# Scratch output of the layer-1 duplicate count in a two-layer GNN kernel with hand-written semaphores

A Trainium2 kernel in raw Bass, reviewed for correctness before it was run.

## The reference

~~~python
import numpy as np
import jax
import jax.numpy as jnp
def _softmax(x, axis=-1):
    return jax.nn.softmax(x, axis=axis)
def _gelu(x):
    return jax.nn.gelu(x, approximate=True)
def _silu(x):
    return jax.nn.silu(x)
def _sigmoid(x):
    return jax.nn.sigmoid(x)
def _layernorm(x, axis=-1, eps=1e-05):
    m = jnp.mean(x, axis=axis, keepdims=True)
    v = jnp.var(x, axis=axis, keepdims=True)
    return (x - m) / jnp.sqrt(v + eps)
def _scatter_add(tgt, idx, src, axis=0):
    return tgt.at[idx].add(src)
def _segment_sum(src, seg, n):
    return jax.ops.segment_sum(src, seg, n)
kernel_name = 'mk_gnn_preln_d2_gnn_r64_58d3a8'
def setup_inputs(seed: int=0):
    np.random.seed(seed)
    _w = jnp.asarray
    def _rec_inputs():
        import jax
        import jax.numpy as jnp
        _gk = jax.random.key(seed)
        x = -0.0005121 + 1.001 * jax.random.normal(jax.random.fold_in(_gk, 1), (100000, 32), jnp.float32)
        src = jax.random.randint(jax.random.fold_in(_gk, 2), (50000,), 0, 100000, jnp.int32)
        dst = jnp.minimum((100000 * jax.random.uniform(jax.random.fold_in(_gk, 3), (50000,)) ** 2.0).astype(jnp.int32), 99999)
        _o = jnp.argsort(dst, stable=True)
        src = src[_o]
        dst = dst[_o]
        edge_attr_3 = 0.000549083 + 1.00031 * jax.random.normal(jax.random.fold_in(_gk, 12), (50000, 3), jnp.float32)
        edge_attr_32 = -9.77346e-05 + 0.999888 * jax.random.normal(jax.random.fold_in(_gk, 13), (50000, 32), jnp.float32)
        edge_attr_5 = -0.000325185 + 1.00005 * jax.random.normal(jax.random.fold_in(_gk, 14), (50000, 5), jnp.float32)
        edge_weight1 = 0.000452788 + 0.999756 * jax.random.normal(jax.random.fold_in(_gk, 16), (50000, 1), jnp.float32)
        return (x, src, dst, edge_attr_3, edge_attr_32, edge_attr_5, edge_weight1)
    x, src, dst, edge_attr_3, edge_attr_32, edge_attr_5, edge_weight1 = _rec_inputs()
    def _L0_gnn_setup():
        import jax, jax.numpy as jnp
        import numpy as np
        import math
        M = 8
        COMBOS = [(0, 0, 0), (0, 1, 1), (1, 0, 1), (1, 1, 0), (1, 1, 1), (2, 1, 1)]
        def _cg_coeff(j1, m1, j2, m2, j3, m3):
            if m3 != m1 + m2:
                return 0.0
            f = math.factorial
            vmin = max(0, j2 - j3 - m1, j1 + m2 - j3)
            vmax = min(j1 + j2 - j3, j1 - m1, j2 + m2)
            pref = (2 * j3 + 1) * f(j3 + j1 - j2) * f(j3 - j1 + j2) * f(j1 + j2 - j3) / f(j1 + j2 + j3 + 1)
            pref *= f(j3 + m3) * f(j3 - m3) * f(j1 - m1) * f(j1 + m1) * f(j2 - m2) * f(j2 + m2)
            s = 0.0
            for v in range(vmin, vmax + 1):
                s += (-1) ** v / (f(v) * f(j1 + j2 - j3 - v) * f(j1 - m1 - v) * f(j2 + m2 - v) * f(j3 - j2 + m1 + v) * f(j3 - j1 - m2 + v))
            return math.sqrt(pref) * s
        def _su2_cg(l1, l2, l3):
            C = np.zeros((2 * l1 + 1, 2 * l2 + 1, 2 * l3 + 1), dtype=np.complex128)
            for m1 in range(-l1, l1 + 1):
                for m2 in range(-l2, l2 + 1):
                    m3 = m1 + m2
                    if -l3 <= m3 <= l3:
                        C[m1 + l1, m2 + l2, m3 + l3] = _cg_coeff(l1, m1, l2, m2, l3, m3)
            return C
        def _qmat(l):
            q = np.zeros((2 * l + 1, 2 * l + 1), dtype=np.complex128)
            for m in range(-l, 0):
                q[l + m, l + abs(m)] = 1 / np.sqrt(2)
                q[l + m, l - abs(m)] = -1j / np.sqrt(2)
            q[l, l] = 1.0
            for m in range(1, l + 1):
                q[l + m, l + abs(m)] = (-1) ** m / np.sqrt(2)
                q[l + m, l - abs(m)] = 1j * (-1) ** m / np.sqrt(2)
            return (-1j) ** l * q
        def _so3_cg(l1, l2, l3):
            C = np.einsum('ij,kl,mn,ikn->jlm', _qmat(l1), _qmat(l2), np.conj(_qmat(l3)).T, _su2_cg(l1, l2, l3))
            assert np.abs(C.imag).max() < 1e-06
            C = C.real
            return C / np.linalg.norm(C)
        CG = {c: jnp.asarray(_so3_cg(*c), dtype=jnp.float32) for c in COMBOS}
        N, E = (100000, 25000)
        ks = jax.random.split(jax.random.key(seed), 6)
        return {'node_irreps': jax.random.normal(ks[0], (N, 4 * M), jnp.float32), 'edge_index': jax.random.randint(ks[1], (2, E), 0, N, dtype=jnp.int32), 'sh0': jax.random.normal(ks[2], (E, 1), jnp.float32), 'sh1': jax.random.normal(ks[3], (E, 3), jnp.float32), 'sh2': jax.random.normal(ks[4], (E, 5), jnp.float32), 'W': jax.random.normal(ks[5], (len(COMBOS), M, M), jnp.float32)}
    _L0_gnn_all = _L0_gnn_setup()
    _L0_gnn_in = {k: v for k, v in _L0_gnn_all.items() if k in ('W',)}
    del _L0_gnn_all
    def _L1_gnn_setup():
        import jax, jax.numpy as jnp
        import numpy as np
        N_NODES = 50000
        N_EDGES = 25000
        D_FEAT = 32
        key = jax.random.key(seed)
        k1, k2, k3, k4 = jax.random.split(key, 4)
        node_feat = jax.random.normal(k1, (N_NODES, D_FEAT), dtype=jnp.float32)
        edge_feat = jax.random.normal(k2, (N_EDGES, D_FEAT), dtype=jnp.float32)
        eps = jnp.zeros((1,), dtype=jnp.float32)
        src = jax.random.randint(k3, (N_EDGES,), 0, N_NODES, dtype=jnp.int64)
        dst = jax.random.randint(k4, (N_EDGES,), 0, N_NODES, dtype=jnp.int64)
        return {'node_feat': node_feat, 'edge_feat': edge_feat, 'eps': eps, 'src': src, 'dst': dst}
    _L1_gnn_all = _L1_gnn_setup()
    _L1_gnn_in = {k: v for k, v in _L1_gnn_all.items() if k in ('eps',)}
    del _L1_gnn_all
    return {'x': x, 'src': src, 'dst': dst, 'edge_attr_3': edge_attr_3, 'edge_attr_32': edge_attr_32, 'edge_attr_5': edge_attr_5, 'edge_weight1': edge_weight1, 'L0_gnn_W': _L0_gnn_in['W'], 'L1_gnn_eps': _L1_gnn_in['eps']}
def reference(x, src, dst, edge_attr_3, edge_attr_32, edge_attr_5, edge_weight1, L0_gnn_W, L1_gnn_eps):
    import jax
    import jax.numpy as jnp
    def _L0_gnn_ref(node_irreps, edge_index, sh0, sh1, sh2, W):
        import jax, jax.numpy as jnp
        import numpy as np
        import math
        M = 8
        COMBOS = [(0, 0, 0), (0, 1, 1), (1, 0, 1), (1, 1, 0), (1, 1, 1), (2, 1, 1)]
        def _cg_coeff(j1, m1, j2, m2, j3, m3):
            if m3 != m1 + m2:
                return 0.0
            f = math.factorial
            vmin = max(0, j2 - j3 - m1, j1 + m2 - j3)
            vmax = min(j1 + j2 - j3, j1 - m1, j2 + m2)
            pref = (2 * j3 + 1) * f(j3 + j1 - j2) * f(j3 - j1 + j2) * f(j1 + j2 - j3) / f(j1 + j2 + j3 + 1)
            pref *= f(j3 + m3) * f(j3 - m3) * f(j1 - m1) * f(j1 + m1) * f(j2 - m2) * f(j2 + m2)
            s = 0.0
            for v in range(vmin, vmax + 1):
                s += (-1) ** v / (f(v) * f(j1 + j2 - j3 - v) * f(j1 - m1 - v) * f(j2 + m2 - v) * f(j3 - j2 + m1 + v) * f(j3 - j1 - m2 + v))
            return math.sqrt(pref) * s
        def _su2_cg(l1, l2, l3):
            C = np.zeros((2 * l1 + 1, 2 * l2 + 1, 2 * l3 + 1), dtype=np.complex128)
            for m1 in range(-l1, l1 + 1):
                for m2 in range(-l2, l2 + 1):
                    m3 = m1 + m2
                    if -l3 <= m3 <= l3:
                        C[m1 + l1, m2 + l2, m3 + l3] = _cg_coeff(l1, m1, l2, m2, l3, m3)
            return C
        def _qmat(l):
            q = np.zeros((2 * l + 1, 2 * l + 1), dtype=np.complex128)
            for m in range(-l, 0):
                q[l + m, l + abs(m)] = 1 / np.sqrt(2)
                q[l + m, l - abs(m)] = -1j / np.sqrt(2)
            q[l, l] = 1.0
            for m in range(1, l + 1):
                q[l + m, l + abs(m)] = (-1) ** m / np.sqrt(2)
                q[l + m, l - abs(m)] = 1j * (-1) ** m / np.sqrt(2)
            return (-1j) ** l * q
        def _so3_cg(l1, l2, l3):
            C = np.einsum('ij,kl,mn,ikn->jlm', _qmat(l1), _qmat(l2), np.conj(_qmat(l3)).T, _su2_cg(l1, l2, l3))
            assert np.abs(C.imag).max() < 1e-06
            C = C.real
            return C / np.linalg.norm(C)
        CG = {c: jnp.asarray(_so3_cg(*c), dtype=jnp.float32) for c in COMBOS}
        N, E = (node_irreps.shape[0], edge_index.shape[1])
        src = node_irreps[edge_index[0]]
        feats = {0: src[:, :M][:, :, None], 1: src[:, M:].reshape(E, M, 3)}
        sh = {0: sh0, 1: sh1, 2: sh2}
        msg = {0: jnp.zeros((E, M, 1), node_irreps.dtype), 1: jnp.zeros((E, M, 3), node_irreps.dtype)}
        for idx, (le, ln, lo) in enumerate(COMBOS):
            base = jnp.einsum('ijk,ei,emj->emk', CG[le, ln, lo], sh[le], feats[ln])
            msg[lo] = msg[lo] + jnp.einsum('io,eik->eok', W[idx], base)
        tgt = edge_index[1]
        agg0 = jax.ops.segment_sum(msg[0].reshape(E, M), tgt, num_segments=N)
        agg1 = jax.ops.segment_sum(msg[1].reshape(E, 3 * M), tgt, num_segments=N)
        return jnp.concatenate([agg0, agg1], axis=1)
    def _L1_gnn_ref(node_feat, edge_feat, eps, src, dst):
        import jax, jax.numpy as jnp
        import numpy as np
        N_NODES = 50000
        N_EDGES = 25000
        D_FEAT = 32
        m = jax.nn.relu(node_feat[src] + edge_feat)
        neigh = jax.ops.segment_sum(m, dst, num_segments=node_feat.shape[0])
        return (1.0 + eps[0]) * node_feat + neigh
    edge_index = jnp.stack([src, dst])
    h = jnp.maximum(_layernorm(x, axis=-1), 0.0)
    x = x + _L0_gnn_ref(h, edge_index, edge_weight1, edge_attr_3, edge_attr_5, L0_gnn_W)
    h = jnp.maximum(_layernorm(x, axis=-1), 0.0)
    x = x + _L1_gnn_ref(h, edge_attr_32, L1_gnn_eps, src, dst)
    return x
_drawn_inputs = setup_inputs
def setup_inputs(seed=0):
    import zlib
    import numpy as np
    out = dict(_drawn_inputs(seed))
    spreads = {}
    factors = {}
    for name, (base, spread) in spreads.items():
        noise = np.random.default_rng([zlib.crc32(name.encode()), seed]).standard_normal(out[name].shape)
        drawn = base * np.exp(spread * noise) if base else spread * noise
        out[name] = jnp.asarray(drawn.astype(out[name].dtype))
    for name, factor in factors.items():
        out[name] = (out[name] * factor).astype(out[name].dtype)
    return out
~~~

## The kernel before

This version failed with a data race:

~~~text
RaceCondition: Single-core race (core 0)
WRITE(junk) without proper synchronization with prior op WRITE(junk) which is DVE instruction #22, but this WRITE is only synchronized with DVE instructions through #21.
Prior Instruction I-1868 : DVE TensorScalarPtr wait:S[l1_dstT_ready]>=1 out=[dt.float32@junk_set:[[256, 128], [1, 128]], dt.float32@earlier_n_set:[[2, 128], [1, 1]]] in=[dt.float32@dstT0_set:[[512, 128], [1, 128]], dt.float32@dst_all_set:[[392, 128], [1, 1]], dt.float32@earlier_set:[[384, 128], [1, 128]]] op0=AluOpType.is_equal reverse0=False op1=AluOpType.mult reverse1=False apply_transpose=False is_tensor_scalar_addr=False is_scalar_tensor_tensor=True is_tensor_tensor_scan=False negate_second_output=False  update:S[l1_earlier_ready]++1
Current Instruction I-1869 : DVE TensorScalarPtr out=[dt.float32@junk_set:[[256, 128], [1, 256]], dt.float32@earlier_n_set+1:[[2, 128], [1, 1]]] in=[dt.float32@dstT0_set:[[512, 128], [1, 256]], dt.float32@dst_all_set+1:[[392, 128], [1, 1]], dt.float32@earlier_set+128:[[384, 128], [1, 256]]] op0=AluOpType.is_equal reverse0=False op1=AluOpType.mult reverse1=False apply_transpose=False is_tensor_scalar_addr=False is_scalar_tensor_tensor=True is_tensor_tensor_scan=False negate_second_output=False  update:S[l1_earlier_ready]++1
~~~

~~~python
import math
from contextlib import ExitStack
import numpy as np
import concourse.bass as bass
import concourse.mybir as mybir
P = 128
NODES, FEAT, EDGES = 100000, 32, 50000
MULT = 8
SPH = 9
EPS_LN = 1e-5
PAIRS_PER_CHUNK = 7
CHUNK = 2 * PAIRS_PER_CHUNK
CHUNKS_PER_BODY = 2
BODY = CHUNK * CHUNKS_PER_BODY
BODY_PAIRS = BODY // 2
BODIES = -(-EDGES // (P * BODY))
TILES = BODIES * BODY
PAIRS = TILES // 2
SPARE = NODES
PAD_DST = NODES + 2 * P
DENSE_ROWS = 56
DENSE_STEPS = 2 * -(-(PAD_DST + 1) // (2 * P * DENSE_ROWS))
ROWS_PER_PART = DENSE_STEPS * DENSE_ROWS
TABLE = P * ROWS_PER_PART
AHEAD = {1: 2, 2: 6}
COMBOS = [(0, 0, 0), (0, 1, 1), (1, 0, 1), (1, 1, 0), (1, 1, 1), (2, 1, 1)]
def clebsch_gordan():
    f = math.factorial
    def coefficient(j1, m1, j2, m2, j3, m3):
        if m3 != m1 + m2:
            return 0.0
        low = max(0, j2 - j3 - m1, j1 + m2 - j3)
        high = min(j1 + j2 - j3, j1 - m1, j2 + m2)
        pref = (2 * j3 + 1) * f(j3 + j1 - j2) * f(j3 - j1 + j2) * f(j1 + j2 - j3) / f(j1 + j2 + j3 + 1)
        pref *= f(j3 + m3) * f(j3 - m3) * f(j1 - m1) * f(j1 + m1) * f(j2 - m2) * f(j2 + m2)
        s = 0.0
        for v in range(low, high + 1):
            s += (-1) ** v / (f(v) * f(j1 + j2 - j3 - v) * f(j1 - m1 - v) * f(j2 + m2 - v)
                              * f(j3 - j2 + m1 + v) * f(j3 - j1 - m2 + v))
        return math.sqrt(pref) * s
    def su2(l1, l2, l3):
        c = np.zeros((2 * l1 + 1, 2 * l2 + 1, 2 * l3 + 1), dtype=np.complex128)
        for m1 in range(-l1, l1 + 1):
            for m2 in range(-l2, l2 + 1):
                if -l3 <= m1 + m2 <= l3:
                    c[m1 + l1, m2 + l2, m1 + m2 + l3] = coefficient(l1, m1, l2, m2, l3, m1 + m2)
        return c
    def real_basis(l):
        q = np.zeros((2 * l + 1, 2 * l + 1), dtype=np.complex128)
        for m in range(-l, 0):
            q[l + m, l + abs(m)] = 1 / np.sqrt(2)
            q[l + m, l - abs(m)] = -1j / np.sqrt(2)
        q[l, l] = 1.0
        for m in range(1, l + 1):
            q[l + m, l + abs(m)] = (-1) ** m / np.sqrt(2)
            q[l + m, l - abs(m)] = 1j * (-1) ** m / np.sqrt(2)
        return (-1j) ** l * q
    out = {}
    for l1, l2, l3 in COMBOS:
        c = np.einsum("ij,kl,mn,ikn->jlm", real_basis(l1), real_basis(l2),
                      np.conj(real_basis(l3)).T, su2(l1, l2, l3)).real
        out[l1, l2, l3] = (c / np.linalg.norm(c)).astype(np.float32)
    return out
def channel(f):
    return (0, f, 0) if f < MULT else (1, (f - MULT) // 3, (f - MULT) % 3)
def cg_table():
    cg = clebsch_gordan()
    sph = [(0, 0)] + [(1, i) for i in range(3)] + [(2, i) for i in range(5)]
    table = np.zeros((FEAT, FEAT, SPH), np.float32)
    for fi in range(FEAT):
        ln, _, j = channel(fi)
        for fo in range(FEAT):
            lo, _, k = channel(fo)
            for s, (le, i) in enumerate(sph):
                if (le, ln, lo) in cg:
                    table[fi, fo, s] = cg[le, ln, lo][i, j, k]
    return table.reshape(FEAT, FEAT * SPH)
W_BLOCKS = [(0, 3), (1, 1), (2, 4), (5, 5)]
def build(nc, x, src, dst, sh, edge_feat, cg, w_rows, eps, x1, out):
    fp32, i32 = mybir.dt.float32, mybir.dt.int32
    ALU, ACT, AX = mybir.AluOpType, mybir.ActivationFunctionType, mybir.AxisListType
    OUTS = FEAT * SPH
    ds = bass.ds
    with ExitStack() as ctx:
        def sb(name, shape, dt=fp32):
            return ctx.enter_context(nc.sbuf_tensor(name, shape, dt))
        def ps(name, shape):
            return ctx.enter_context(nc.psum_tensor(name, shape, fp32))
        def sem(name):
            return ctx.enter_context(nc.semaphore(name))
        sh_all = sb("sh_all", [P, TILES * SPH])
        edge_all = sb("edge_all", [P, TILES * FEAT])
        dst_int = sb("dst_int", [P, TILES], i32)
        dst_all = sb("dst_all", [P, TILES])
        off_spare = sb("off_spare", [P, TILES])
        row_all = sb("row_all", [P, TILES], i32)
        fetched = sb("fetched", [P, TILES * FEAT])
        ident = sb("ident", [P, P])
        earlier = sb("earlier", [P, 3 * P])
        spare_int = sb("spare_int", [P, 2], i32)
        spare = sb("spare", [P, 2])
        cg_sb = sb("cg_sb", [2 * FEAT, OUTS])
        w_sb = sb("w_sb", [2 * FEAT, len(W_BLOCKS) * MULT])
        mix = sb("mix", [2 * FEAT, OUTS])
        ln_eps = sb("ln_eps", [P, 1])
        gin_scale = sb("gin_scale", [P, 1])
        src_ring = sb("src_ring", [P, BODY], i32)
        gather_ring = sb("gather_ring", [P, BODY, FEAT])
        dst_ring = sb("dst_ring", [P, BODY])
        row_ring = sb("row_ring", [P, BODY], i32)
        sum_ring = sb("sum_ring", [P, BODY, FEAT])
        h_ring = sb("h_ring", [P, BODY, FEAT])
        hT = sb("hT", [2 * FEAT, 2, P])
        same = sb("same", [P, 2, 2, 2 * P])
        msg = sb("msg", [P, 2, 2, FEAT])
        prod = sb("prod", [P, 2, FEAT, SPH])
        junk = sb("junk", [P, 2 * P])
        earlier_n = sb("earlier_n", [P, 2])
        shift = sb("shift", [P, 2])
        ln_sum = sb("ln_sum", [P, CHUNK])
        centred = sb("centred", [P, CHUNK, FEAT])
        square = sb("square", [P, CHUNK, FEAT])
        ln_var = sb("ln_var", [P, CHUNK])
        ln_std = sb("ln_std", [P, CHUNK])
        ln_rstd = sb("ln_rstd", [P, CHUNK])
        normed = sb("normed", [P, CHUNK, FEAT])
        D = DENSE_ROWS
        dx = sb("dx", [P, 2, D, FEAT])
        d_out = sb("d_out", [P, 2, D, FEAT])
        d_cen = sb("d_cen", [P, D, FEAT])
        d_sq = sb("d_sq", [P, D, FEAT])
        d_h = sb("d_h", [P, D, FEAT])
        d_sum = sb("d_sum", [P, D])
        d_var = sb("d_var", [P, D])
        d_std = sb("d_std", [P, D])
        d_rstd = sb("d_rstd", [P, D])
        dstT = [ps(f"dstT{i}", [P, 512]) for i in range(2)]
        hT_ps = ps("hT_ps", [P, 512])
        y = [ps(f"y{i}", [P, 2, 512]) for i in range(2)]
        total = ps("total", [P, 512])
        edges_in = sem("edges_in")
        feat_in = sem("feat_in")
        x1_copied = sem("x1_copied")
        masks_ready = sem("masks_ready")
        consts_step = sem("consts_step")
        consts_ready = sem("consts_ready")
        dst_ready = sem("dst_ready")
        names = ["added", "dstT_ready", "hT_ready", "hT_copied", "y_ready", "y_used", "same_ready",
                 "earlier_ready", "shift_ready", "msg_ready", "total_ready", "total_copied",
                 "ring_dst_ready", "summed", "centred_ready", "square_ready", "var_ready", "std_ready",
                 "rstd_ready", "normed_ready", "chunk_ready", "unrelued", "src0", "src1",
                 "gathered0", "gathered1", "fetched0", "fetched1", "rows_ready", "gather_begun", "add_begun"]
        S = {layer: {n: sem(f"l{layer}_{n}") for n in names} for layer in (1, 2)}
        dn = {n: sem("dense_" + n) for n in ["in0", "in1", "summed", "centred", "square", "var", "std",
                                              "rstd", "h", "out", "stored0", "stored1"]}
        block = ctx.enter_context(nc.Block())
        def wait(eng, s, value):
            if isinstance(value, int) and value <= 0:
                return
            eng.wait_ge(s, value)
        def add_landed(i, pair):
            if isinstance(i, int) and i * BODY_PAIRS + pair < 0:
                return 0
            return i * BODY_PAIRS + pair + 2
        def bodies(eng, body):
            body(0)
            with eng.Fori(1, BODIES) as i:
                body(i)
        def cols(i, k, n, width=1):
            return ds(i * (BODY * width) + k * width, n * width)
        @block.sync
        def _(sp):
            def fetch(layer):
                s = S[layer]
                src_sem = [s["src0"], s["src1"]]
                fetched_sem = [s["fetched0"], s["fetched1"]]
                gathered = [s["gathered0"], s["gathered1"]]
                sp.dma_start(src_ring[:, 0:CHUNK], src[:, 0:CHUNK]).then_inc(src_sem[0], 16)
                with sp.Fori(0, BODIES) as i:
                    for h in range(2):
                        nxt = 1 - h
                        sp.wait_ge(s["gather_begun"], i * 2 + h + 1)
                        sp.dma_start(src_ring[:, nxt * CHUNK:(nxt + 1) * CHUNK],
                                     src[:, cols(i, (h + 1) * CHUNK, CHUNK)]).then_inc(src_sem[nxt], 16)
                        sp.wait_ge(gathered[h], i * (16 * CHUNK) + 16 * CHUNK)
                        sp.dma_start(fetched[:, cols(i, h * CHUNK, CHUNK, FEAT)],
                                     gather_ring[:, h * CHUNK:(h + 1) * CHUNK, :].rearrange("p t f -> p (t f)"))\
                            .then_inc(fetched_sem[h], 16)
                sp.wait_ge(src_sem[0], 16 * (BODIES + 1))
            sp.dma_start(dst_int[:, :], dst).then_inc(edges_in, 16)
            sp.dma_start(cg_sb[0:FEAT, :], cg).then_inc(edges_in, 16)
            sp.dma_start(cg_sb[FEAT:2 * FEAT, :], cg).then_inc(edges_in, 16)
            sp.dma_start(w_sb[:, :], w_rows).then_inc(edges_in, 16)
            sp.dma_start(gin_scale[:, :], eps.to_broadcast([P, 1])).then_inc(edges_in, 16)
            sp.dma_start(sh_all[:, :], sh).then_inc(edges_in, 16)
            sp.dma_start(x1.rearrange("(a b) f -> a (b f)", a=1024),
                         x.rearrange("(a b) f -> a (b f)", a=1024)).then_inc(x1_copied, 16)
            fetch(1)
            sp.dma_start(edge_all[:, :], edge_feat).then_inc(feat_in, 16)
            fetch(2)
        @block.gpsimd
        def _(pool):
            def gather(layer, table, i, h, k):
                s = S[layer]
                t = h * CHUNK + k
                if k == 0:
                    pool.wait_ge(s[f"src{h}"], i * 16 + 16)
                    pool.wait_ge(s[f"fetched{h}"], i * 16)
                    pool.sem_inc(s["gather_begun"], 1)
                pool.indirect_dma_start(gather_ring[:, t, :], None, table,
                                        bass.IndirectOffsetOnAxis(src_ring[:, t:t + 1], 0))\
                    .then_inc(s[f"gathered{h}"], 16)
            def add(layer, table, i, pair):
                s = S[layer]
                pool.wait_ge(s["total_copied"], i * BODY_PAIRS + pair + 1)
                pool.wait_ge(s["added"], i * (32 * BODY_PAIRS) + 32 * pair)
                pool.sem_inc(s["add_begun"], 1)
                for t in (2 * pair, 2 * pair + 1):
                    pool.indirect_dma_start(table, bass.IndirectOffsetOnAxis(row_ring[:, t:t + 1], 0),
                                            sum_ring[:, t, :], None, compute_op=ALU.add)\
                        .then_inc(s["added"], 16)
            def layer_dmas(layer, source, target, wait_for_target):
                ahead = AHEAD[layer]
                with pool.Fori(0, ahead) as i:
                    for t in range(BODY):
                        gather(layer, source, i, t // CHUNK, t % CHUNK)
                wait_for_target()
                with pool.Fori(ahead, BODIES) as i:
                    for pair in range(BODY_PAIRS):
                        for t in (2 * pair, 2 * pair + 1):
                            gather(layer, source, i, t // CHUNK, t % CHUNK)
                        add(layer, target, i - ahead, pair)
                with pool.Fori(BODIES - ahead, BODIES) as i:
                    for pair in range(BODY_PAIRS):
                        add(layer, target, i, pair)
                pool.wait_ge(S[layer]["added"], 32 * PAIRS)
            nc.gpsimd.memset(ident[:, :], 0.0).then_inc(masks_ready, 1)
            nc.gpsimd.memset(earlier[:, :], 1.0).then_inc(masks_ready, 1)
            nc.gpsimd.iota(spare_int[:, :], pattern=[[P, 2]], base=SPARE, channel_multiplier=1)\
                .then_inc(masks_ready, 1)
            pool.wait_ge(masks_ready, 3)
            nc.gpsimd.affine_select(out=ident[:, :], in_=ident[:, :], compare_op=ALU.not_equal, fill=1.0,
                                    base=0, pattern=[[-1, P]], channel_multiplier=1).then_inc(masks_ready, 1)
            for at in (0, 2 * P):
                nc.gpsimd.affine_select(out=earlier[:, at:at + P], in_=earlier[:, at:at + P],
                                        compare_op=ALU.is_gt, fill=0.0, base=0, pattern=[[-1, P]],
                                        channel_multiplier=1).then_inc(masks_ready, 1)
            layer_dmas(1, x, x1, lambda: pool.wait_ge(x1_copied, 16))
            pool.wait_ge(S[1]["fetched0"], 16 * BODIES)
            pool.wait_ge(S[1]["fetched1"], 16 * BODIES)
            def dense_stored():
                pool.wait_ge(dn["stored0"], 16 * (DENSE_STEPS // 2))
                pool.wait_ge(dn["stored1"], 16 * (DENSE_STEPS // 2))
            layer_dmas(2, x1, out, dense_stored)
        @block.scalar
        def _(act):
            def ring_dst(layer, i, h):
                s = S[layer]
                wait(act, s["dstT_ready"], i * BODY_PAIRS + (h - 1) * PAIRS_PER_CHUNK)
                nc.scalar.activation(dst_ring[:, h * CHUNK:(h + 1) * CHUNK],
                                     dst_all[:, cols(i, h * CHUNK, CHUNK)], ACT.Copy)\
                    .then_inc(s["ring_dst_ready"], 1)
            def norm_square(layer, i, h):
                s = S[layer]
                act.wait_ge(s["centred_ready"], i * 2 + h + 1)
                nc.scalar.activation(square[:, :, :], centred[:, :, :], ACT.Square).then_inc(s["square_ready"], 1)
            def norm_std(layer, i, h):
                s = S[layer]
                act.wait_ge(s["var_ready"], i * 2 + h + 1)
                nc.scalar.activation(ln_std[:, :], ln_var[:, :], ACT.Sqrt, bias=ln_eps[:, :],
                                     scale=1.0 / FEAT).then_inc(s["std_ready"], 1)
            def copy_total(layer, i, pair):
                s = S[layer]
                act.wait_ge(s["total_ready"], i * BODY_PAIRS + pair + 1)
                wait(act, s["add_begun"], add_landed(i, pair - BODY_PAIRS))
                slot = 64 * (pair % 2)
                nc.scalar.activation(sum_ring[:, 2 * pair:2 * pair + 2, :],
                                     total[:, slot:slot + 2 * FEAT].rearrange("p (a f) -> p a f", a=2),
                                     ACT.Copy).then_inc(s["total_copied"], 1)
            def copy_hT(i, pair):
                s = S[1]
                act.wait_ge(s["hT_ready"], i * BODY_PAIRS + pair + 1)
                wait(act, s["y_ready"], i * BODY_PAIRS + pair - 1)
                slot = pair % 2
                nc.scalar.activation(hT[:, slot, :], hT_ps[0:2 * FEAT, slot * P:(slot + 1) * P], ACT.Copy)\
                    .then_inc(s["hT_copied"], 1)
            act.wait_ge(consts_ready, 1)
            act.wait_ge(dst_ready, 1)
            def layer1(i):
                ring_dst(1, i, 0)
                norm_square(1, i, 0)
                norm_std(1, i, 0)
                for pair in range(BODY_PAIRS):
                    if pair == 3:
                        ring_dst(1, i, 1)
                        norm_square(1, i, 1)
                        norm_std(1, i, 1)
                    copy_hT(i, pair)
                    if pair:
                        copy_total(1, i, pair - 1)
                copy_total(1, i, BODY_PAIRS - 1)
            bodies(act, layer1)
            act.wait_ge(S[1]["added"], 32 * PAIRS)
            x1_rows = x1.rearrange("(p r) f -> p (r f)", p=P)
            out_rows = out.rearrange("(p r) f -> p (r f)", p=P)
            def dense_load(i, h):
                act.dma_start(dx[:, h, :, :].rearrange("p r f -> p (r f)"),
                              x1_rows[:, ds(i * (2 * D * FEAT) + h * D * FEAT, D * FEAT)])\
                    .then_inc(dn[f"in{h}"], 16)
            dense_load(0, 0)
            dense_load(0, 1)
            def dense(i, last=False):
                for h in range(2):
                    act.wait_ge(dn["centred"], i * 2 + h + 1)
                    nc.scalar.activation(d_sq[:, :, :], d_cen[:, :, :], ACT.Square).then_inc(dn["square"], 1)
                    act.wait_ge(dn["var"], i * 2 + h + 1)
                    nc.scalar.activation(d_std[:, :], d_var[:, :], ACT.Sqrt, bias=ln_eps[:, :],
                                         scale=1.0 / FEAT).then_inc(dn["std"], 1)
                    act.wait_ge(dn["out"], i * 2 + h + 1)
                    act.dma_start(out_rows[:, ds(i * (2 * D * FEAT) + h * D * FEAT, D * FEAT)],
                                  d_out[:, h, :, :].rearrange("p r f -> p (r f)")).then_inc(dn[f"stored{h}"], 16)
                    if not last:
                        dense_load(i + 1, h)
            with act.Fori(0, DENSE_STEPS // 2 - 1) as i:
                dense(i)
            dense(DENSE_STEPS // 2 - 1, last=True)
            act.wait_ge(S[1]["dstT_ready"], PAIRS)
            def relu_message(i, h):
                s = S[2]
                act.wait_ge(s["unrelued"], i * 2 + h + 1)
                wait(act, s["total_ready"], i * BODY_PAIRS + (h - 1) * PAIRS_PER_CHUNK)
                nc.scalar.activation(h_ring[:, h * CHUNK:(h + 1) * CHUNK, :], normed[:, :, :], ACT.Relu)\
                    .then_inc(s["chunk_ready"], 1)
            def layer2(i):
                for h in range(2):
                    ring_dst(2, i, h)
                    norm_square(2, i, h)
                    norm_std(2, i, h)
                    relu_message(i, h)
                    for pair in range(h * PAIRS_PER_CHUNK, (h + 1) * PAIRS_PER_CHUNK):
                        copy_total(2, i, pair)
            bodies(act, layer2)
        @block.vector
        def _(dve):
            bc = lambda ap, shape: ap.to_broadcast(shape)
            nc.vector.memset(ln_eps[:, :], EPS_LN).then_inc(consts_step, 1)
            dve.wait_ge(edges_in, 16 * 6)
            dve.wait_ge(masks_ready, 6)
            cg_v = cg_sb[:, :].rearrange("p (g s) -> p g s", s=SPH)
            mix_v = mix[:, :].rearrange("p (g s) -> p g s", s=SPH)
            w_v = w_sb[:, :].rearrange("p (b o) -> p b o", b=len(W_BLOCKS))
            nc.vector.tensor_tensor(mix_v[:, 0:MULT, :], cg_v[:, 0:MULT, :],
                                    w_v[:, 0, :].unsqueeze(2).to_broadcast([2 * FEAT, MULT, SPH]), ALU.mult)\
                .then_inc(consts_step, 1)
            for blk, s0, s1 in ((1, 0, 1), (2, 1, 4), (3, 4, 9)):
                for k in range(3):
                    nc.vector.tensor_tensor(
                        mix_v[:, MULT + k:FEAT:3, s0:s1], cg_v[:, MULT + k:FEAT:3, s0:s1],
                        w_v[:, blk, :].unsqueeze(2).to_broadcast([2 * FEAT, MULT, s1 - s0]), ALU.mult)\
                        .then_inc(consts_step, 1)
            nc.vector.tensor_copy(dst_all[:, :], dst_int[:, :]).then_inc(consts_step, 1)
            nc.vector.tensor_copy(spare[:, :], spare_int[:, :]).then_inc(consts_step, 1)
            nc.vector.tensor_scalar(gin_scale[:, :], gin_scale[:, :], 1.0, None, ALU.add).then_inc(consts_step, 1)
            dve.wait_ge(consts_step, 14)
            for b in range(2):
                last = nc.vector.tensor_scalar(off_spare[:, b:TILES:2], dst_all[:, b:TILES:2],
                                               spare[:, b:b + 1], None, ALU.subtract)
                last.then_inc(consts_step, 1)
            dve.wait_ge(consts_step, 16)
            dve.sem_inc(consts_ready, 1)
            dve.sem_inc(dst_ready, 1)
            def normalise(layer, i, h):
                s = S[layer]
                c1 = i * 2 + h + 1
                rows = fetched[:, cols(i, h * CHUNK, CHUNK, FEAT)].rearrange("p (t f) -> p t f", f=FEAT)
                wide = [P, CHUNK, FEAT]
                dve.wait_ge(s[f"fetched{h}"], i * 16 + 16)
                nc.vector.tensor_reduce(ln_sum[:, :], rows, axis=AX.X, op=ALU.add).then_inc(s["summed"], 1)
                dve.wait_ge(s["summed"], c1)
                nc.vector.scalar_tensor_tensor(out=centred[:, :, :], in0=ln_sum[:, :].unsqueeze(2).to_broadcast(wide),
                                               scalar=-1.0 / FEAT, in1=rows, op0=ALU.mult, op1=ALU.add)\
                    .then_inc(s["centred_ready"], 1)
                dve.wait_ge(s["square_ready"], c1)
                nc.vector.tensor_reduce(ln_var[:, :], square[:, :, :], axis=AX.X, op=ALU.add)\
                    .then_inc(s["var_ready"], 1)
                dve.wait_ge(s["std_ready"], c1)
                nc.vector.reciprocal(ln_rstd[:, :], ln_std[:, :]).then_inc(s["rstd_ready"], 1)
                dve.wait_ge(s["rstd_ready"], c1)
                if layer == 1:
                    wait(dve, s["hT_ready"], i * BODY_PAIRS + (h - 1) * PAIRS_PER_CHUNK)
                    to, done = h_ring[:, h * CHUNK:(h + 1) * CHUNK, :], s["chunk_ready"]
                else:
                    if not (isinstance(i, int) and i == 0 and h == 0):
                        dve.wait_ge(s["chunk_ready"], c1 - 1)
                    to, done = normed[:, :, :], s["normed_ready"]
                nc.vector.scalar_tensor_tensor(out=to, in0=centred[:, :, :], scalar=0.0,
                                               in1=ln_rstd[:, :].unsqueeze(2).to_broadcast(wide),
                                               op0=ALU.max, op1=ALU.mult).then_inc(done, 1)
                if layer == 2:
                    feats = edge_all[:, cols(i, h * CHUNK, CHUNK, FEAT)].rearrange("p (t f) -> p t f", f=FEAT)
                    dve.wait_ge(s["normed_ready"], c1)
                    nc.vector.tensor_tensor(normed[:, :, :], normed[:, :, :], feats, ALU.add)\
                        .then_inc(s["unrelued"], 1)
            def compare(layer, i, pair):
                s = S[layer]
                slot = pair % 2
                dve.wait_ge(s["dstT_ready"], i * BODY_PAIRS + pair + 1)
                wait(dve, s["total_ready"], i * BODY_PAIRS + pair - 1)
                for b in range(2):
                    last = nc.vector.tensor_scalar(same[:, slot, b, :], dstT[slot][:, 0:2 * P],
                                                   dst_all[:, cols(i, 2 * pair + b, 1)], None, ALU.is_equal)
                last.then_inc(s["same_ready"], 1)
            def count_earlier(i, pair):
                s = S[1]
                slot = pair % 2
                for b in range(2):
                    n = (b + 1) * P
                    last = nc.vector.scalar_tensor_tensor(
                        out=junk[:, 0:n], in0=dstT[slot][:, 0:n], scalar=dst_all[:, cols(i, 2 * pair + b, 1)],
                        in1=earlier[:, b * P:b * P + n], op0=ALU.is_equal, op1=ALU.mult,
                        accum_out=earlier_n[:, b:b + 1])
                    last.then_inc(s["earlier_ready"], 1)
            def layer1(i):
                normalise(1, i, 0)
                s = S[1]
                for pair in range(BODY_PAIRS):
                    if pair == 3:
                        normalise(1, i, 1)
                    slot = pair % 2
                    q1 = i * BODY_PAIRS + pair + 1
                    t2 = cols(i, 2 * pair, 2)
                    dve.wait_ge(s["dstT_ready"], q1)
                    count_earlier(i, pair)
                    compare(1, i, pair)
                    dve.wait_ge(s["earlier_ready"], i * (2 * BODY_PAIRS) + 2 * pair + 2)
                    nc.vector.scalar_tensor_tensor(out=shift[:, :], in0=earlier_n[:, :], scalar=0.0,
                                                   in1=off_spare[:, t2], op0=ALU.is_gt, op1=ALU.mult)\
                        .then_inc(s["shift_ready"], 1)
                    dve.wait_ge(s["y_ready"], q1)
                    sph = sh_all[:, cols(i, 2 * pair, 2, SPH)].rearrange("p (t o s) -> p t o s", t=2, o=1)
                    nc.vector.tensor_tensor(prod[:, :, :, :],
                                            y[slot][:, :, 0:OUTS].rearrange("p t (g s) -> p t g s", s=SPH),
                                            sph.to_broadcast([P, 2, FEAT, SPH]), ALU.mult)\
                        .then_inc(s["y_used"], 1)
                    dve.wait_ge(s["shift_ready"], q1)
                    nc.vector.tensor_tensor(row_all[:, t2], dst_all[:, t2], shift[:, :], ALU.subtract)
                    wait(dve, s["add_begun"], add_landed(i, pair - BODY_PAIRS))
                    nc.vector.tensor_tensor(row_ring[:, 2 * pair:2 * pair + 2], dst_all[:, t2], shift[:, :],
                                            ALU.subtract).then_inc(s["rows_ready"], 1)
                    dve.wait_ge(s["y_used"], q1)
                    nc.vector.tensor_reduce(msg[:, slot, :, :], prod[:, :, :, :], axis=AX.X, op=ALU.add)\
                        .then_inc(s["msg_ready"], 1)
            bodies(dve, layer1)
            wide = [P, D, FEAT]
            def dense(i):
                for h in range(2):
                    k1 = i * 2 + h + 1
                    dve.wait_ge(dn[f"in{h}"], i * 16 + 16)
                    nc.vector.tensor_reduce(d_sum[:, :], dx[:, h, :, :], axis=AX.X, op=ALU.add)\
                        .then_inc(dn["summed"], 1)
                    dve.wait_ge(dn["summed"], k1)
                    nc.vector.scalar_tensor_tensor(out=d_cen[:, :, :], in0=d_sum[:, :].unsqueeze(2).to_broadcast(wide),
                                                   scalar=-1.0 / FEAT, in1=dx[:, h, :, :],
                                                   op0=ALU.mult, op1=ALU.add).then_inc(dn["centred"], 1)
                    dve.wait_ge(dn["square"], k1)
                    nc.vector.tensor_reduce(d_var[:, :], d_sq[:, :, :], axis=AX.X, op=ALU.add)\
                        .then_inc(dn["var"], 1)
                    dve.wait_ge(dn["std"], k1)
                    nc.vector.reciprocal(d_rstd[:, :], d_std[:, :]).then_inc(dn["rstd"], 1)
                    dve.wait_ge(dn["rstd"], k1)
                    nc.vector.scalar_tensor_tensor(out=d_h[:, :, :], in0=d_cen[:, :, :], scalar=0.0,
                                                   in1=d_rstd[:, :].unsqueeze(2).to_broadcast(wide),
                                                   op0=ALU.max, op1=ALU.mult).then_inc(dn["h"], 1)
                    dve.wait_ge(dn["h"], k1)
                    wait(dve, dn[f"stored{h}"], i * 16)
                    nc.vector.scalar_tensor_tensor(out=d_out[:, h, :, :], in0=d_h[:, :, :],
                                                   scalar=gin_scale[:, :], in1=dx[:, h, :, :],
                                                   op0=ALU.mult, op1=ALU.add).then_inc(dn["out"], 1)
            with dve.Fori(0, DENSE_STEPS // 2) as i:
                dense(i)
            dve.wait_ge(feat_in, 16)
            dve.wait_ge(S[1]["total_ready"], PAIRS)
            dve.wait_ge(S[1]["added"], 32 * PAIRS)
            def ring_rows(i, h):
                wait(dve, S[2]["add_begun"], add_landed(i, (h - 1) * PAIRS_PER_CHUNK - 1))
                nc.vector.tensor_copy(row_ring[:, h * CHUNK:(h + 1) * CHUNK], row_all[:, cols(i, h * CHUNK, CHUNK)])\
                    .then_inc(S[2]["rows_ready"], 1)
            def layer2(i):
                for h in range(2):
                    normalise(2, i, h)
                    ring_rows(i, h)
                    for pair in range(h * PAIRS_PER_CHUNK, (h + 1) * PAIRS_PER_CHUNK):
                        compare(2, i, pair)
            bodies(dve, layer2)
        @block.tensor
        def _(pe):
            def spread_dst(layer, i, pair):
                s = S[layer]
                slot = pair % 2
                if pair % PAIRS_PER_CHUNK == 0:
                    pe.wait_ge(s["ring_dst_ready"], i * 2 + pair // PAIRS_PER_CHUNK + 1)
                wait(pe, s["same_ready"], i * BODY_PAIRS + pair - 1)
                for b in range(2):
                    t = 2 * pair + b
                    last = nc.tensor.matmul(dstT[slot][:, b * P:(b + 1) * P],
                                            dst_ring[:, t:t + 1].to_broadcast([P, P]), ident[:, :],
                                            start=True, stop=True)
                last.then_inc(s["dstT_ready"], 1)
            def expand(i, pair):
                s = S[1]
                slot = pair % 2
                nc.tensor.transpose(hT_ps[0:2 * FEAT, slot * P:(slot + 1) * P],
                                    h_ring[:, 2 * pair:2 * pair + 2, :].rearrange("p t f -> p (t f)"),
                                    ident[:, :]).then_inc(s["hT_ready"], 1)
                pe.wait_ge(s["hT_copied"], i * BODY_PAIRS + pair + 1)
                wait(pe, s["y_used"], i * BODY_PAIRS + pair - 1)
                for b in range(2):
                    rows = slice(b * FEAT, (b + 1) * FEAT)
                    last = nc.tensor.matmul(y[slot][:, b, 0:OUTS], hT[rows, slot, :], mix[rows, :],
                                            start=True, stop=True)
                last.then_inc(s["y_ready"], 1)
            def combine(layer, i, pair):
                s = S[layer]
                slot = pair % 2
                pe.wait_ge(s["same_ready"], i * BODY_PAIRS + pair + 1)
                if layer == 1:
                    pe.wait_ge(s["msg_ready"], i * BODY_PAIRS + pair + 1)
                wait(pe, s["total_copied"], i * BODY_PAIRS + pair - 1)
                for a in range(2):
                    to = total[:, 64 * slot + a * FEAT:64 * slot + (a + 1) * FEAT]
                    for b in range(2):
                        m = msg[:, slot, b, :] if layer == 1 else h_ring[:, 2 * pair + b, :]
                        last = nc.tensor.matmul(to, same[:, slot, b, a * P:(a + 1) * P], m,
                                                start=(b == 0), stop=(b == 1))
                last.then_inc(s["total_ready"], 1)
            pe.wait_ge(consts_ready, 1)
            def layer1(i):
                for pair in range(BODY_PAIRS):
                    if pair % PAIRS_PER_CHUNK == 0:
                        pe.wait_ge(S[1]["chunk_ready"], i * 2 + pair // PAIRS_PER_CHUNK + 1)
                    wait(pe, S[1]["hT_copied"], i * BODY_PAIRS + pair - 1)
                    spread_dst(1, i, pair)
                    expand(i, pair)
                    if pair:
                        combine(1, i, pair - 1)
                combine(1, i, BODY_PAIRS - 1)
            bodies(pe, layer1)
            pe.wait_ge(S[1]["total_copied"], PAIRS)
            pe.wait_ge(S[1]["same_ready"], PAIRS)
            def layer2(i):
                for h in range(2):
                    for pair in range(h * PAIRS_PER_CHUNK, (h + 1) * PAIRS_PER_CHUNK):
                        spread_dst(2, i, pair)
                        if pair % PAIRS_PER_CHUNK == 0:
                            pe.wait_ge(S[2]["chunk_ready"], i * 2 + h + 1)
                        else:
                            combine(2, i, pair - 1)
                    combine(2, i, (h + 1) * PAIRS_PER_CHUNK - 1)
            bodies(pe, layer2)
def kernel(x, src, dst, edge_attr_3, edge_attr_32, edge_attr_5, edge_weight1, L0_gnn_W, L1_gnn_eps):
    import concourse.bacc as bacc
    from concourse.bass_utils import run_bass_kernel_spmd
    def padded(a, rows, fill=0):
        a = np.asarray(a)
        out = np.full((rows,) + a.shape[1:], fill, a.dtype)
        out[:len(a)] = a
        return out
    slots = P * TILES
    src_cols = np.zeros((P, TILES + CHUNK), np.int32)
    src_cols[:, :TILES] = padded(src, slots).reshape(P, TILES)
    sh = np.concatenate([np.asarray(edge_weight1), np.asarray(edge_attr_3), np.asarray(edge_attr_5)], axis=1)
    w = np.asarray(L0_gnn_W)
    w_rows = np.stack([np.stack([w[W_BLOCKS[b][channel(f)[0]], channel(f)[1]] for b in range(len(W_BLOCKS))])
                       for f in range(FEAT)]).reshape(FEAT, -1)
    arrays = {
        "x": padded(x, TABLE),
        "src": src_cols,
        "dst": padded(dst, slots, PAD_DST).reshape(P, TILES),
        "sh": padded(sh, slots).reshape(P, TILES * SPH),
        "edge_feat": padded(edge_attr_32, slots).reshape(P, TILES * FEAT),
        "cg": cg_table(),
        "w_rows": np.concatenate([w_rows, w_rows]),
        "eps": np.asarray(L1_gnn_eps).reshape(1, 1),
    }
    nc = bacc.Bacc("TRN2", target_bir_lowering=False, num_devices=1)
    feeds, args = {}, []
    for name, a in arrays.items():
        feeds[f"in_{name}"] = np.ascontiguousarray(a)
        args.append(nc.dram_tensor(f"in_{name}", a.shape, mybir.dt.from_np(a.dtype), kind="ExternalInput").ap())
    x1 = nc.dram_tensor("x1", (TABLE, FEAT), mybir.dt.float32, kind="Internal").ap()
    out = nc.dram_tensor("out", (TABLE, FEAT), mybir.dt.float32, kind="ExternalOutput").ap()
    build(nc, *args, x1, out)
    result = run_bass_kernel_spmd(nc, [feeds], core_ids=[0])
    return result.results[0]["out"][:NODES]
~~~

## The change

For each pair of 128-edge tiles, layer 1 counts how many earlier edges share a destination, so that only the first edge of a group adds to the real row and the others go to spare rows. The count is the accumulator output of `scalar_tensor_tensor`, and the elementwise result goes to `junk`, which nothing reads. The change widens `junk` to three tiles and gives the two instructions of a pair separate column ranges. They can then run back to back without a wait between them.

~~~diff
--- before.py
+++ after.py
@@ -113,9 +113,9 @@
         hT = sb("hT", [2 * FEAT, 2, P])
         same = sb("same", [P, 2, 2, 2 * P])
         msg = sb("msg", [P, 2, 2, FEAT])
         prod = sb("prod", [P, 2, FEAT, SPH])
-        junk = sb("junk", [P, 2 * P])
+        junk = sb("junk", [P, 3 * P])
         earlier_n = sb("earlier_n", [P, 2])
         shift = sb("shift", [P, 2])
         ln_sum = sb("ln_sum", [P, CHUNK])
         centred = sb("centred", [P, CHUNK, FEAT])
@@ -415,9 +415,9 @@
                 slot = pair % 2
                 for b in range(2):
                     n = (b + 1) * P
                     last = nc.vector.scalar_tensor_tensor(
-                        out=junk[:, 0:n], in0=dstT[slot][:, 0:n], scalar=dst_all[:, cols(i, 2 * pair + b, 1)],
+                        out=junk[:, b * P:b * P + n], in0=dstT[slot][:, 0:n], scalar=dst_all[:, cols(i, 2 * pair + b, 1)],
                         in1=earlier[:, b * P:b * P + n], op0=ALU.is_equal, op1=ALU.mult,
                         accum_out=earlier_n[:, b:b + 1])
                     last.then_inc(s["earlier_ready"], 1)
             def layer1(i):
~~~

## The check

The check is the build for the chip, then a run in the instruction-level simulator with its race detector on. The run must end, and the outputs must be finite and agree with the reference within bounds. The ways it can end:

A. it passes
B. a data race: two accesses to the same memory (SBUF, PSUM or DRAM) that nothing orders, a PSUM bank conflict among them
C. a semaphore race: a wait that different increments can meet, or an increment or clear that is not ordered with a wait and can change what the wait sees
D. deadlock or hang: instructions wait on each other for ever, whether the build finds the cycle, the simulator stops, or the run times out
E. NaN or inf turns up in an output or on the way
F. wrong values: finite, but they differ from the reference by more than the check allows
G. a read of memory that was never written or still holds another tile's data, or an access out of bounds
H. the build refuses the kernel: no space, an operand or instruction that the hardware rules do not allow, or a check of the builder such as low-precision accumulation
I. the chip stops the program with an error

## The review, before the run

**The changed area.** With b=0 the instruction writes `junk[:, 0:128]`. With b=1 it writes `junk[:, 128:384]`, which just fits `[P, 3 * P]`. The accumulators are separate columns, `earlier_n[:, b:b + 1]`. The mask slice `earlier[:, b * P:b * P + n]` is unchanged.

The next pair rewrites `junk` and `earlier_n`. Before that, VectorE has waited `earlier_ready >= 28i + 2*pair + 2`, matching two increments per pair, and `shift_ready >= q1`, which covers the read of `earlier_n`. The same holds from pair 13 into the next body.

**Space.** BODIES is 14, TILES 392 and PAIRS 196. SBUF comes to about 202.5 KB per partition, 512 bytes more than before, under the roughly 208 KiB (213 KB) usable. PSUM is 2 + 1 + 4 + 1 = 8 banks.

**VectorE against itself, layer 1.**
- `shift` and `prod` are rewritten after the `earlier_ready` wait of the new pair. That increment follows the old readers in program order.
- `msg[slot]` and `same[slot]` are rewritten after `total_ready >= pair - 1`, so combine(pair-2) is done.
- The layer-norm scratch is chained through `summed`, `square_ready`, `std_ready` and `rstd_ready`.

**PE and ScalarE.**
- `dstT[slot]` is rewritten after `same_ready >= pair - 1`; compare follows the count on VectorE.
- `y[slot]` waits `y_used`.
- `hT` waits `y_ready`.
- `hT_ps` keeps both slots in one bank, but `expand` waits for its own `hT_copied` before the next transpose.

**DMA rings.**
- An add issues two DMAs and waits `added >= 32*q` first. `add_begun >= q + 2` therefore proves that add q landed, which guards `row_ring` and `sum_ring`.
- The rows of the two scatters are disjoint: duplicates go to 100000 + p + 128b, and padding uses row 100256 of 100352.
- `src_ring` halves are overwritten after `gathered` for their old contents.
- `gather_ring` waits `fetched`.
- `add` has no wait on `rows_ready`, but `total_copied` implies it through `msg_ready` in layer 1 and `same_ready` in layer 2.

**Deadlock.** At pair 13 VectorE waits for `add_begun >= 14i + 1`, the add of pair 0 in the same body. That add needs `copy_total(i, 0)`, which ScalarE reaches at pair 1, and gathers that depend only on SP. Layer 2 with six bodies ahead closes the same way.

**Layer change and dense pass.** Pool, ScalarE and VectorE wait `added >= 6272`. PE waits `total_copied` and `same_ready` at 196. Dense stores are counted 7 × 16 per half before the layer-2 adds. Seven double steps of 112 rows cover 784 rows per partition.

**Numerics.** Everything is fp32, and indices stay below 2^24. Each `total` group finishes before the next `start` in that bank. `mix` is fully written, and the padded rows are finite.

**Least trusted place.** `total` keeps both slots in one bank, 64 columns apart. `wait(pe, s["total_copied"], i * BODY_PAIRS + pair - 1)` orders combine(p) only after copy_total(p-2).

In layer 1 the `hT_copied` wait of the next `expand` usually orders copy_total(p-1) too. It does not at pair 13, where combine(13) has no `expand` in front of it. In layer 2 nothing orders combine(p) against copy_total(p-1) within a chunk. The addresses are disjoint (columns 0:64 and 64:128), so the data are safe.

The Trainium skill's page on PSUM says that a TensorE write and a ScalarE access to one bank and quadrant at once collide even at disjoint columns. A detector that widens PSUM accesses to banks would stop here with B. The reported race compares address ranges. The rest of the ordering is address-level and consistent, so a detector working by address finds nothing.

Two scatters in flight on one table are a smaller risk, if indirect writes are treated as covering the whole table.

Chances: A 57%, B 32%, C 3%, D 3%, E 1%, F 2%, G 1%, H 1%, I 0%.

Forecast: A

## The result

The version failed with a data race.

~~~text
PsumBankConflict: PSUM bank conflict (core 0): PE WRITE(total) and the earlier Activation READ(total) both use PSUM bank 7, partitions 0-31, and nothing orders them: the earlier instruction is Activation instruction #33 and engine PE is only synchronized with Activation instructions through #32. Two engines may not access one 2048-byte PSUM bank within the same 32-partition quadrant at the same time, reads included and whether or not their bytes overlap (here partitions 0-127 on Activation and 0-127 on PE): the bank is one single-ported RAM per partition and the hardware does not arbitrate. On trn2 the NEFF runs to completion and NRT reports TRAINIUM_NC_ERROR_TYPE_PSUM_COLLISION (NRT_EXEC_COMPLETED_WITH_ERR, code 1004), a colliding read can return corrupted data and a colliding Activation or DVE write is mostly dropped; measured for every pairing of a PE write, an Activation read or write and a DVE read or write in one block, clean across quadrants and across banks. Order the two with a semaphore wait, or put them on different banks. (neuron-cc's scheduler fences such pairs, in a pass concourse does not run; Tile serializes the accesses to each PSUM bank.)
Prior Instruction I-1413 : ACT Activation wait:S[l1_total_ready]>=13 out=[dt.float32@sum_ring_set+768:[[896, 128], [1, 64]]] in=[dt.float32@total_set:[[512, 128], [1, 64]], 0, 1, 0] func=ActivationFunctionType.Copy  update:S[l1_total_copied]++1
Current Instruction I-3423 :  PE Matmult wait:S[l1_total_copied]>=12 out=[dt.float32@total_set+64:[[512, 128], [1, 32]]] in=[dt.float32@msg_set+64:[[128, 128], [1, 32]], dt.float32@same_set+512:[[1024, 128], [1, 128]]] start_tensor_calc=True stop_tensor_calc=False tile_size=(128, 128) tile_position=(0, 0) 
~~~

## The repair

A later version passed the same check. Against the failing version:

~~~diff
--- before.py
+++ after.py
@@ -273,16 +273,15 @@
                 s = S[layer]
                 act.wait_ge(s["total_ready"], i * BODY_PAIRS + pair + 1)
                 wait(act, s["add_begun"], add_landed(i, pair - BODY_PAIRS))
-                slot = 64 * (pair % 2)
                 nc.scalar.activation(sum_ring[:, 2 * pair:2 * pair + 2, :],
-                                     total[:, slot:slot + 2 * FEAT].rearrange("p (a f) -> p a f", a=2),
+                                     total[:, 0:2 * FEAT].rearrange("p (a f) -> p a f", a=2),
                                      ACT.Copy).then_inc(s["total_copied"], 1)
             def copy_hT(i, pair):
                 s = S[1]
                 act.wait_ge(s["hT_ready"], i * BODY_PAIRS + pair + 1)
                 wait(act, s["y_ready"], i * BODY_PAIRS + pair - 1)
                 slot = pair % 2
-                nc.scalar.activation(hT[:, slot, :], hT_ps[0:2 * FEAT, slot * P:(slot + 1) * P], ACT.Copy)\
+                nc.scalar.activation(hT[:, slot, :], hT_ps[0:2 * FEAT, 0:P], ACT.Copy)\
                     .then_inc(s["hT_copied"], 1)
             act.wait_ge(consts_ready, 1)
             act.wait_ge(dst_ready, 1)
@@ -509,7 +508,7 @@
             def expand(i, pair):
                 s = S[1]
                 slot = pair % 2
-                nc.tensor.transpose(hT_ps[0:2 * FEAT, slot * P:(slot + 1) * P],
+                nc.tensor.transpose(hT_ps[0:2 * FEAT, 0:P],
                                     h_ring[:, 2 * pair:2 * pair + 2, :].rearrange("p t f -> p (t f)"),
                                     ident[:, :]).then_inc(s["hT_ready"], 1)
                 pe.wait_ge(s["hT_copied"], i * BODY_PAIRS + pair + 1)
@@ -525,9 +524,9 @@
                 pe.wait_ge(s["same_ready"], i * BODY_PAIRS + pair + 1)
                 if layer == 1:
                     pe.wait_ge(s["msg_ready"], i * BODY_PAIRS + pair + 1)
-                wait(pe, s["total_copied"], i * BODY_PAIRS + pair - 1)
+                wait(pe, s["total_copied"], i * BODY_PAIRS + pair)
                 for a in range(2):
-                    to = total[:, 64 * slot + a * FEAT:64 * slot + (a + 1) * FEAT]
+                    to = total[:, a * FEAT:(a + 1) * FEAT]
                     for b in range(2):
                         m = msg[:, slot, b, :] if layer == 1 else h_ring[:, 2 * pair + b, :]
                         last = nc.tensor.matmul(to, same[:, slot, b, a * P:(a + 1) * P], m,
@@ -538,7 +537,7 @@
                 for pair in range(BODY_PAIRS):
                     if pair % PAIRS_PER_CHUNK == 0:
                         pe.wait_ge(S[1]["chunk_ready"], i * 2 + pair // PAIRS_PER_CHUNK + 1)
-                    wait(pe, S[1]["hT_copied"], i * BODY_PAIRS + pair - 1)
+                    wait(pe, S[1]["hT_copied"], i * BODY_PAIRS + pair)
                     spread_dst(1, i, pair)
                     expand(i, pair)
                     if pair:
~~~

## Which parts matter

Each of these was run through the same check:

- the repair without its part at lines 541 to 541 (from `wait(pe, S[1]["hT_copied"], i * BODY_PAIRS + pair - 1)`) of the failing version: passed the check
- only the part of the repair at lines 512 to 512 (from `nc.tensor.transpose(hT_ps[0:2 * FEAT, slot * P:(slot + 1) * P],`) of the failing version: read memory that it had not written, or went out of bounds ("RuntimeError: Attempt to read data for psum tensor hT_ps (id: 3) accessed memory that's uninitialized")
- only the part of the repair at lines 528 to 530 (from `wait(pe, s["total_copied"], i * BODY_PAIRS + pair - 1)`) of the failing version: read memory that it had not written, or went out of bounds ("RuntimeError: Attempt to read data for psum tensor total (id: 6) accessed memory that's uninitialized")
- the repair without its part at lines 276 to 278 (from `slot = 64 * (pair % 2)`) of the failing version: read memory that it had not written, or went out of bounds ("RuntimeError: Attempt to read data for psum tensor total (id: 6) accessed memory that's uninitialized")
- the repair without its part at lines 285 to 285 (from `nc.scalar.activation(hT[:, slot, :], hT_ps[0:2 * FEAT, slot * P:(slot `) of the failing version: read memory that it had not written, or went out of bounds ("RuntimeError: Attempt to read data for psum tensor hT_ps (id: 3) accessed memory that's uninitialized")
- the repair without its part at lines 512 to 512 (from `nc.tensor.transpose(hT_ps[0:2 * FEAT, slot * P:(slot + 1) * P],`) of the failing version: gave wrong values ("output 0 (100000, 32): relative error 6.289e-01 (under 2e-2 is asked for); farthest at (0, 24): 127.03656005859375 for 74.54351806640625")

## Why

The fault is in `combine` and predates the change. `total = ps("total", [P, 512])` is one 2 KiB bank, bank 7 of the eight in use. `combine` and `copy_total` alternate between columns 0:64 and 64:128 of it. `wait(pe, s["total_copied"], i * BODY_PAIRS + pair - 1)` lets pair p start once the copy of pair p-2 is done. That protects the bytes, since p-2 used the same columns. It does not keep PE out of the bank while ScalarE reads the other half for pair p-1.

The message counts out exactly. Offset `sum_ring_set+768` is 24 × 32, so the prior instruction is `copy_total(1, 0, 12)`, which waits for 13. The matmul has `total_set+64` and waits for `l1_total_copied` >= 12, so it is `combine(1, 0, 13)` with a = 0, b = 0.

ScalarE runs three instructions (`ring_dst`, `norm_square`, `norm_std`) at the start of the body and three more at pair 3, one `copy_hT` per pair, and one `copy_total` per pair from pair 1. That makes `copy_hT(0, 13)` number 32 and `copy_total(1, 0, 12)` number 33. `expand(0, 13)` waited for number 32, and nothing makes PE wait for number 33.

Earlier pairs of the body escape because `combine(p)` follows `expand(p+1)`. Its `hT_copied` wait covers `copy_hT(p+1)`, which ScalarE runs after `copy_total(p-1)`. The call `combine(1, i, BODY_PAIRS - 1)` has no `expand` of a further pair in front of it.

By the code, layer 2 has the same gap for six of the seven pairs of each chunk. Only a chunk's first pair is covered, by `chunk_ready`. The failing run stopped before layer 2, so this is not run.

The previous version stopped at the `junk` race in pair 0 and never got this far. The widened `junk` stays in the version that passed. It cured its own race and has nothing to do with bank 7.

By the code, the line of the repair that cures is `wait(pe, s["total_copied"], i * BODY_PAIRS + pair)`. Combine of pair p now waits for the copy of p-1, so the read is complete before PE writes the bank. This is a real ordering in both layers.

Two columns ranges are then no longer needed, and `combine` and `copy_total` both move to 0:64. These two moves must come together. Lines 528 to 530 alone, or the repair without lines 276 to 278, leave `copy_total` reading columns that are never written, and both runs fail on that.

The `hT_ps` edits address no conflict visible in the code. `expand` already waits for its own `hT_copied` before PE reaches the next transpose. The repair without line 541 passed, so tightening that wait was not needed for the check. The `hT_ps` column moves at 512 and 285 are also a matched pair:
- without 285, an unwritten read;
- without 512, wrong values, because odd pairs write columns that `copy_hT` no longer reads.

Those failures show that the two must agree, not that either is needed. Leaving out both was not run.

The smallest repair the code supports is the wait alone, with both column slots kept. It was not run by itself.

## On a chip

Yes, if the two accesses overlap in time: the Trainium skill's page on PSUM reports that a TensorE write and a ScalarE read in one bank and quadrant raise `PSUM_COLLISION` (status 1004) even at disjoint columns, and that the read mostly returns wrong data. Here that read fills `sum_ring`, which is added into `x1` or `out`. How often the two would overlap on silicon is not shown.

## The review in hindsight

The review found the cause and chose another letter. It named `total`, the wait, pair 13 of layer 1 and the open pairs of layer 2, and it cited the rule that disjoint columns collide.

Two steps then undid this. "The addresses are disjoint (columns 0:64 and 64:128), so the data are safe" contradicts the rule it goes on to cite, since a colliding read can return wrong data even when the columns are disjoint.

"The reported race compares address ranges" was used as evidence about the detector. That race was on `junk`, an SBUF tensor, where no bank rule applies, so it could say nothing about PSUM.

The review had already judged `hT_ps` by bank and found the wait that closes it. The same test on `total` finds no such wait, since `pair - 1` leaves one copy outstanding. The check's own list puts a PSUM bank conflict under B, so that was enough for B without inferring the detector's method from the `junk` race.

The account of the `junk` change was right, and its findings elsewhere agree with the repaired version passing.

## What to carry to other kernels

Double buffering by columns inside one PSUM bank, on the same partitions, separates bytes, not accesses. For each bank, check that every access by one engine, reads included, is ordered by a wait against the accesses of any other engine to that bank and quadrant, not only against those to the same columns. Look hardest at the last trip of a software-pipelined loop, where a wait that ordered the pair by accident may be missing. When a repair clears the first reported race, review the code behind it afresh, because the earlier run stopped there.
